# A change to a kernel

A Trainium2 kernel in raw Bass. Each change is traced through the code before it is run; then its result is given, and at the end why.

## The inputs

The reference program's inputs, by name, type and shape:

~~~text
x: float32 [32, 128, 128]
ctx_1024: float32 [32, 128, 128]
L0_xattn_Wi_w: float32 [8, 384]
L0_xattn_Wi_b: float32 [8]
L0_xattn_Wf_w: float32 [8, 384]
L0_xattn_Wf_b: float32 [8]
L0_xattn_gn_w: float32 [128]
L0_xattn_gn_b: float32 [128]
L0_ffn_gate_w: float32 [128, 8]
L0_ffn_w1: float32 [8, 128, 512]
L0_ffn_w2: float32 [8, 512, 128]
L1_xattn_w_q: float32 [128, 1024]
L1_xattn_w_k: float32 [128, 1024]
L1_xattn_w_v: float32 [128, 1024]
L1_xattn_w_o: float32 [1024, 128]
L1_ffn_Win: float32 [128, 64]
L1_ffn_bin_: float32 [64]
L1_ffn_W1: float32 [64, 16]
L1_ffn_b1: float32 [64, 16]
L1_ffn_W2: float32 [64, 16]
L1_ffn_b2: float32 [64]
L1_ffn_Wout: float32 [64, 128]
L1_ffn_bout: float32 [128]
~~~

## The kernel

This version passes the check below. Parts that the changes do not touch are left out, as marked.

~~~python
from contextlib import ExitStack
import concourse.bass as bass
from concourse import mybir
F32 = mybir.dt.float32
F32R = mybir.dt.float32r
BF16 = mybir.dt.bfloat16
U32 = mybir.dt.uint32
ALU = mybir.AluOpType
ACT = mybir.ActivationFunctionType
AX = mybir.AxisListType.X
P = 128
G = 4
T = G * P
H0, D0 = 8, 16
E0, F0 = 8, 512
FC = F0 // P
NU = E0 * FC
H1, D1 = 16, 64
HQ = 4
NK = (H1 // HQ) * G
MI = 8
ROW2 = 32
BIG = 1e30
UNIT_AT = [16, 18, 20, 22, 24, 26]
LAG = 3
HS_AT = {21: 0, 25: 1, 31: 2}
MLP_AT = 8
EPS = 1e-5
class Group:
    def __init__(self, base, off=0):
        self.base, self.off = base, off
    def count(self, per, n):
        return self.base * per + (self.off * per + n)
    def known(self):
        return isinstance(self.base, int)
    def shift(self, d):
        return Group(self.base, self.off + d)
class Signal:
    def __init__(self, sem, per):
        self.sem, self.per = sem, per
    def at(self, g, n=None):
        v = g.count(self.per, self.per if n is None else n)
        return max(v, 0) if isinstance(v, int) else v
class Chain:
    def __init__(self, signal, eng):
        self.s, self.eng = signal, eng
    def begin(self, g):
        self.g, self.n = g, 0
    def link(self, ins):
        self.n += 1
        ins.then_inc(self.s.sem, 1)
        self.eng.wait_ge(self.s.sem, self.s.at(self.g, self.n))
    def end(self):
        assert self.n == self.s.per, (self.n, self.s.per)
def build(nc, x, ctx_in, Wi_w, Wi_b, Wf_w, Wf_b, gn_w, gn_b, gate_w, w1, w2, w_q, w_k, w_v, w_o,
          Win, bin_, W1, b1, W2, b2, Wout, bout, out):
    NG = x.shape[0] // G
# ... lines 58 to 60 left out
    with ExitStack() as es:
        def sb(name, shape, dt=F32):
            return es.enter_context(nc.sbuf_tensor(name, shape, dt))
        def sig(name, per):
            return Signal(es.enter_context(nc.semaphore(name)), per)
        bank = [es.enter_context(nc.psum_tensor(f"bank{i}", [P, T], F32)) for i in range(8)]
        UP = bank[0:3]
        YB = bank[3:5]
        TB = bank[5]
        XB = bank[6]
        HB = bank[7]
        PTB = [XB, UP[2]]
        KB = [[UP[1], UP[0], UP[2], UP[0]]] + [[UP[1], UP[0], TB, UP[2]]] * 3
# ... lines 74 to 85 left out
        wgc = sb("wgc", [P, ROW2 * 2])
        gbias = sb("gbias", [ROW2 * 2, 1])
        gnw = sb("gnw", [P, P])
        gnb = sb("gnb", [P, P])
        wgate = sb("wgate", [P, E0])
        w1h, w1l = sb("w1h", [P, E0, F0], F32R), sb("w1l", [P, E0, F0], F32R)
        w2h, w2l = sb("w2h", [P, NU, P], F32R), sb("w2l", [P, NU, P], F32R)
        wqk_h, wqk_l = sb("wqk_h", [P, H1, P], F32R), sb("wqk_l", [P, H1, P], F32R)
        wvo_h, wvo_l = sb("wvo_h", [P, H1, P], F32R), sb("wvo_l", [P, H1, P], F32R)
        f_in = sb("f_in", [P, MI * P])
        f_bias = sb("f_bias", [P, MI])
        f_out = sb("f_out", [P, MI, P])
        f_last = sb("f_last", [P, P])
        x0, c0 = sb("x0", [P, G, P]), sb("c0", [P, G, P])
        xh = sb("xh", [P, G, P])
        xhT, cT = sb("xhT", [P, G, P]), sb("cT", [P, G, P])
        caug = sb("caug", [P, G, H0, D0 + 1])
        irow, frow = sb("irow", [H0, T]), sb("frow", [H0, T])
        trow = sb("trow", [H0, T])
        acat = sb("acat", [P, T])
        mhl = sb("mhl", [ROW2 * 2, G, P], F32R)
        acol, emd = sb("acol", [P, G, H0]), sb("emd", [P, G, H0])
        work = sb("work", [P, 5632])
        qm = work[:, 0:2048].rearrange("p (n h i) -> p n h i", n=2, h=H0)
        ex = work[:, 2048:3072].rearrange("p (n h i) -> p n h i", n=2, h=4)
        pr = work[:, 3072:4608].rearrange("p (n h i) -> p n h i", n=3, h=HQ)
        pts = work[:, 4608:5632].rearrange("p (n h i) -> p n h i", n=2, h=HQ)
        hs = sb("hs", [P, G * H0, D0 + 1])
        hn = sb("hn", [P, G * H0, D0])
        hq = work[:, 2048:2560].rearrange("p (r d) -> p r d", d=D0)
        sm = sb("sm", [P, 8, 32])
        stats = [sm[:, 6:8, :].rearrange("p a r -> p (a r)")[:, 6 * G * i:6 * G * i + 6 * G].rearrange("p (b s) -> p b s", s=6)
                 for i in range(2)]
        mv = [sb(f"mv{i}", [P, G, 2]) for i in range(4)]
        rstd = [sb(f"rstd{i}", [P, 32 if i == 4 else G]) for i in range(5)]
        x1, x2, x3 = sb("x1", [P, G, P]), sb("x2", [P, G, P]), sb("x3", [P, G, P])
        xh2T = sb("xh2T", [P, G, P])
        x2h, x2l = sb("x2h", [P, T], F32R), sb("x2l", [P, T], F32R)
        logit = sb("logit", [P, G, E0])
        top = sb("top", [P, G, 8])
        topi = sb("topi", [P, G, 8], U32)
        topf = sb("topf", [P, G, 2])
        pe12 = sb("pe12", [P, 4, G])
        comb = sb("comb", [P, 3, G, E0])
        chl = sb("chl", [ROW2 * 2, T], F32R)
        cb = sb("cb", [P, 2, T])
        yacc = sb("yacc", [P, G, P])
        ytmp = sb("ytmp", [P, 2, T])
        uh = sb("uh", [P, HQ, T], F32R)
        ul = sb("ul", [P, HQ, T], F32R)
        cA = sb("cA", [P, G, P])
        cTh, cTl = sb("cTh", [P, G, P], F32R), sb("cTl", [P, G, P], F32R)
        xg = sb("xg", [P, G, P])
        x3h, x3l = sb("x3h", [P, G, P], F32R), sb("x3l", [P, G, P], F32R)
        vv = [cb[:, 0, :], cb[:, 1, :], ytmp[:, 0, :], ytmp[:, 1, :]]
        pm = sb("pm", [P, 3, 3, HQ])
        xh4T = work[:, 3072:3584]
        fh = work[:, 4608:5632].rearrange("p (n t) -> p n t", n=2)
        res = sb("res", [P, G, P])
        x3b = res
        gate_in = es.enter_context(nc.semaphore("gate_in"))
        affine_in = es.enter_context(nc.semaphore("affine_in"))
        set_pool = es.enter_context(nc.semaphore("set_pool"))
        blank = es.enter_context(nc.semaphore("blank"))
        stage_in = [es.enter_context(nc.semaphore(f"stage_in{i}")) for i in range(6)]
        stage_hi = es.enter_context(nc.semaphore("stage_hi"))
        stage_lo = es.enter_context(nc.semaphore("stage_lo"))
        qk_in = es.enter_context(nc.semaphore("qk_in"))
        vo_in = es.enter_context(nc.semaphore("vo_in"))
        dve_first = es.enter_context(nc.semaphore("dve_first"))
        gates_folded = es.enter_context(nc.semaphore("gates_folded"))
        fold_in = es.enter_context(nc.semaphore("fold_in"))
        set_pe = es.enter_context(nc.semaphore("set_pe"))
        set_act = es.enter_context(nc.semaphore("set_act"))
        set_dve = es.enter_context(nc.semaphore("set_dve"))
        ffn_in = es.enter_context(nc.semaphore("ffn_in"))
        ffn_fold = es.enter_context(nc.semaphore("ffn_fold"))
        ffn_pe = es.enter_context(nc.semaphore("ffn_pe"))
        zeroed = es.enter_context(nc.semaphore("zeroed"))
# ... lines 165 to 192 left out
        ca_turned, cth_ready, ctl_ready = sig("ca_turned", 1), sig("cth_ready", 1), sig("ctl_ready", 1)
        xh3_ready, xh3_turned = sig("xh3_ready", 1), sig("xh3_turned", 1)
        x3h_ready, x3l_ready = sig("x3h_ready", 1), sig("x3l_ready", 1)
        u_done, uh_ready, ul_ready = sig("u_done", H1), sig("uh_ready", H1), sig("ul_ready", H1)
        v_done, v_ready = sig("v_done", NK), sig("v_ready", NK)
        a_done, a_max, p_exp = sig("a_done", NK), sig("a_max", NK), sig("p_exp", NK)
        r_ready, p_ready = sig("r_ready", NK), sig("p_ready", NK)
        pt_done, pts_ready, pv_done = sig("pt_done", NK), sig("pts_ready", NK), sig("pv_done", NK)
        x3_ready, x3b_ready = sig("x3_ready", 1), sig("x3b_ready", 1)
        xh4_ready, xh4_turned, xh4T_ready = sig("xh4_ready", 1), sig("xh4_turned", 1), sig("xh4T_ready", 1)
        fu_done, fh_ready, fd_done = sig("fu_done", MI), sig("fh_ready", MI), sig("fd_done", MI)
        res_ready = sig("res_ready", 1)
        selw = ytmp[0:ROW2 * 2, :, :].rearrange("p a (h i) -> p (a h) i", i=P)
        w1row = x1[:, :, :].rearrange("p b d -> p (b d)"), x2[:, :, :].rearrange("p b d -> p (b d)")
        yrow = yacc[:, :, :].rearrange("p b d -> p (b d)")
        win_s, wout_s, b2_rep = yrow[:, 0:64], yrow[0:64, 64:192], yrow[0:64, 192:320]
        bout_row, b2_col = yrow[:, 320:448], yrow[0:64, 448:449]
        bin_c, w1_c, b1_c, w2_c = (logit[:, i, :] for i in range(4))
        wT = work[:, 2048:4096]
# ... lines 212 to 215 left out
        JB = [YB[0], YB[1], UP[2], HB]
# ... lines 217 to 219 left out
        def joined(t, q):
            return t[:, :, :].rearrange("p (i two) d -> p two i d", two=2)[:, q % 2, 4 * (q // 2):4 * (q // 2) + 4]
        def expert_part(e, w1_, w2_):
            if e % 2 == 0:
                return w1_[:, e // 2, :]
            return w2_[:, FC * (e // 2):FC * (e // 2) + FC, :].rearrange("p c d -> p (c d)")
        block = es.enter_context(nc.Block())
        def pick(v, g):
            if g.known():
                return v[g.base + g.off]
            return v[bass.ds(g.base + g.off, 1)].rearrange("o s b d -> (o s) b d")
        def load(sp, signal, dst, src, g):
            sp.dma_start(dst[:, :, :], pick(src, g)).then_inc(signal.sem, 16)
        def store(sp, g):
            sp.dma_start(pick(out_g, g), res[:, :, :]).then_inc(stored.sem, 16)
        def run(body, prologue, epilogue, eng):
            prologue()
            body(Group(0), True, False)
            with eng.Fori(1, NG - 1) as g:
                body(Group(g), True, True)
            body(Group(NG - 1), False, True)
            epilogue(Group(NG - 1))
# ... lines 242 to 284 left out
            def finish(g):
                sp.wait_ge(res_ready.sem, res_ready.at(g))
                store(sp, g)
            def body(g, more, prev):
                if more:
                    sp.wait_ge(x1_ready.sem, x1_ready.at(g))
                    load(sp, x_in, x0, x_g, g.shift(1))
                    sp.wait_ge(caug_ready.sem, caug_ready.at(g))
                    sp.wait_ge(c_turned.sem, c_turned.at(g))
                    load(sp, c_in, c0, c_g, g.shift(1))
                sp.wait_ge(ca_turned.sem, ca_turned.at(g.shift(-1)))
                load(sp, ca_in, cA, c_g, g)
                if prev:
                    finish(g.shift(-1))
# ... lines 299 to 327 left out
            def rsqrt(i, g, var):
                n = var.shape[-1]
                r = rstd[i][:, 0:n]
                pool.wait_ge(ln_var[i].sem, ln_var[i].at(g))
                gp.tensor_tensor(r, var, eps_col[:, 0:n], ALU.add).then_inc(pool_ln[i].sem, 1)
                pool.wait_ge(pool_ln[i].sem, pool_ln[i].at(g))
                gp.tensor_tensor(r, r, neg_half[:, 0:n], ALU.pow).then_inc(ln_rstd[i].sem, 1)
            def masked_queries(g, b):
                if b == 0:
                    pool.wait_ge(xhT_ready.sem, xhT_ready.at(g))
                if b >= 2:
                    pool.wait_ge(s_done.sem, s_done.at(g, 2 * (b - 2) + 2))
                else:
                    pool.wait_ge(s_done.sem, s_done.at(g.shift(-1)))
                gp.tensor_tensor(qm[:, b % 2], xhT[:, b, :].unsqueeze(1).to_broadcast([P, H0, P]),
                                 headmask[:, :].unsqueeze(2).to_broadcast([P, H0, P]),
                                 ALU.mult).then_inc(qm_ready.sem, 1)
            def head_rstd(g, part):
                if part == 0:
                    pool.wait_ge(ln_var[4].sem, ln_var[4].at(g))
                    gp.tensor_tensor(rstd[4][:], sm[:, 5, :], eps_col[:], ALU.add).then_inc(pool_ln[4].sem, 1)
                    pool.wait_ge(pool_ln[4].sem, pool_ln[4].at(g))
                r = rstd[4][:, 8 * part:8 * part + 8]
                gp.tensor_tensor(r, r, neg_half[:, 0:8], ALU.pow).then_inc(ln_rstd[4].sem, 1)
            hb = hn[:].rearrange("p (b h) d -> p b (h d)", b=G)
            row = lambda t: t[:, :].unsqueeze(1).to_broadcast([P, G, P])
            def affine(g):
                pool.wait_ge(hn_scaled.sem, hn_scaled.at(g.shift(-1)))
                gp.tensor_tensor(hb, hb, row(gnw), ALU.mult).then_inc(pool_gn.sem, 1)
                pool.wait_ge(pool_gn.sem, pool_gn.at(g.shift(-1), 1))
                gp.tensor_tensor(hb, hb, row(gnb), ALU.add).then_inc(pool_gn.sem, 1)
            def residual0(g):
                pool.wait_ge(pool_gn.sem, pool_gn.at(g.shift(-1), 2))
                pool.wait_ge(x2_ready.sem, x2_ready.at(g.shift(-1)))
                gp.tensor_tensor(x1[:], hb, x0[:], ALU.add).then_inc(x1_ready.sem, 1)
            def expert_sum(g, e):
                pool.wait_ge(ymul.sem, ymul.at(g, e + 1))
                if e >= 2:
                    pool.wait_ge(yadd.sem, yadd.at(g, e - 1))
                gp.tensor_tensor(yacc[:, :, :].rearrange("p b d -> p (b d)"),
                                 yacc[:, :, :].rearrange("p b d -> p (b d)"), ytmp[:, e % 2, :],
                                 ALU.add).then_inc(yadd.sem, 1)
            def experts(g, more):
                n = g.shift(1)
                if more:
                    rsqrt(0, n, mv[0][:, :, 1])
                    masked_queries(n, 0)
                expert_sum(g, 1)
                if more:
                    masked_queries(n, 1)
                for e in range(2, E0 - 1):
                    expert_sum(g, e)
                    if more and e in (3, 4):
                        masked_queries(n, e - 1)
# ... lines 382 to 404 left out
            def body(g, more, prev):
                experts(g, more)
                attention(g, more)
            def prologue():
                g = Group(0)
                rsqrt(0, g, mv[0][:, :, 1])
                pool.wait_ge(set_pe, n_joined(2, 3))
                for b in range(G):
                    masked_queries(g, b)
                for part in range(4):
                    head_rstd(g, part)
                rsqrt(1, g, mv[1][:, :, 1])
            run(body, prologue, lambda g: None, pool)
        @block.scalar
        def _(act):
            sc = nc.scalar
            act.preload_act_table_set("natural_log_exp_and_others")
            def turned_weights(w, half):
                act.wait_ge(set_pe, n_turned(w, half))
                dst = wT[:, 1024 * (w % 2) + 512 * half:1024 * (w % 2) + 512 * half + 512]
                sc.activation(dst, UP[half][:, :], ACT.Copy).then_inc(set_act, 1)
            def joined_high(w, q):
                act.wait_ge(set_pe, n_joined(w, q))
                sc.activation(joined(wqk_h if w == 1 else wvo_h, q), JB[q][:, :].rearrange("p (i d) -> p i d", i=4),
                              ACT.Copy, scale=D1 ** -0.5 if w == 1 else 1.0).then_inc(set_act, 1)
            def expert_high(e):
                act.wait_ge(stage_in[e % 6], 16 * (e // 6 + 1))
                sc.activation(expert_part(e, w1h, w2h), stage[e % 6], ACT.Copy).then_inc(stage_hi, 1)
            flat = lambda t: t[:].rearrange("p b d -> p (b d)")
            def queries(g):
                act.wait_ge(xh1_turned.sem, xh1_turned.at(g))
                act.wait_ge(s_done.sem, s_done.at(g.shift(-1)))
                sc.activation(flat(xhT), TB[:, :], ACT.Copy).then_inc(xhT_ready.sem, 1)
            def contexts(g):
                act.wait_ge(c_turned.sem, c_turned.at(g))
                act.wait_ge(h_done.sem, h_done.at(g.shift(-1)))
                sc.activation(flat(cT), TB[:, :], ACT.Copy).then_inc(cT_ready.sem, 1)
                sc.activation(caug[:, :, :, 0:D0], c0[:, :, :].rearrange("p b (h d) -> p b h d", h=H0),
                              ACT.Copy).then_inc(caug_ready.sem, 1)
            def gates(g):
                act.wait_ge(gates_done.sem, gates_done.at(g))
                act.wait_ge(dve_rows.sem, dve_rows.at(g.shift(-1)))
                sc.activation(frow[:], TB[ROW2:ROW2 + H0, :], ACT.Identity,
                              bias=gbias[ROW2:ROW2 + H0, :]).then_inc(act_gates.sem, 1)
                sc.activation(irow[:], TB[0:H0, :], ACT.Identity, bias=gbias[0:H0, :]).then_inc(gates_read.sem, 1)
            def softplus(g):
                act.wait_ge(act_gates.sem, act_gates.at(g, 1))
                sc.activation(trow[:], frow[:], ACT.Abs).then_inc(act_gates.sem, 1)
                act.wait_ge(act_gates.sem, act_gates.at(g, 2))
                sc.activation(trow[:], trow[:], ACT.Exp, scale=-1.0).then_inc(act_gates.sem, 1)
                act.wait_ge(act_gates.sem, act_gates.at(g, 3))
                sc.activation(trow[:], trow[:], ACT.Ln, bias=1.0).then_inc(softplus_ready.sem, 1)
            def columns(g):
                act.wait_ge(acat_turned.sem, acat_turned.at(g))
                act.wait_ge(x1_ready.sem, x1_ready.at(g.shift(-1)))
                tb = TB[:, :].rearrange("p (b r) -> p b r", b=G)
                sc.activation(acol[:], tb[:, :, 0:H0], ACT.Copy)
                sc.activation(emd[:], tb[:, :, ROW2:ROW2 + H0], ACT.Exp, scale=-1.0).then_inc(acol_ready.sem, 1)
            def decayed(g, k):
                act.wait_ge(e_added.sem, e_added.at(g, k + 1))
                sc.activation(ex[:, k % 2], ex[:, k % 2], ACT.Exp).then_inc(e_exp.sem, 1)
            def head_outputs(g, b):
                act.wait_ge(h_done.sem, h_done.at(g, 2 * b + 2))
                sc.activation(hs[:, H0 * b:H0 * b + H0, :].rearrange("p h d -> p (h d)"),
                              HB[:, 0:H0 * (D0 + 1)], ACT.Copy).then_inc(hs_ready.sem, 1)
            def tokens2(g):
                act.wait_ge(xh2_turned.sem, xh2_turned.at(g))
                sc.activation(flat(xh2T), TB[:, :], ACT.Copy).then_inc(xh2T_ready.sem, 1)
            def logits(g):
                act.wait_ge(logits_done.sem, logits_done.at(g))
                sc.activation(logit[:].rearrange("p b e -> p (b e)"), TB[:, 0:G * E0], ACT.Copy).then_inc(logits_read.sem, 1)
            def top_weight(g):
                act.wait_ge(top_diff.sem, top_diff.at(g))
                sc.activation(pe12[:, 1, :], pe12[:, 0, :], ACT.Exp).then_inc(top_exp.sem, 1)
            def tokens4(g):
                act.wait_ge(xh4_turned.sem, xh4_turned.at(g))
                sc.activation(xh4T, TB[:, :], ACT.Copy).then_inc(xh4T_ready.sem, 1)
            def mlp_inner(g, c, bank=XB):
                act.wait_ge(fu_done.sem, fu_done.at(g, c + 1))
                if c >= 2:
                    act.wait_ge(fd_done.sem, fd_done.at(g, c - 1))
                sc.activation(fh[:, c % 2, :], bank[:, :], ACT.Relu,
                              bias=f_bias[:, c:c + 1]).then_inc(fh_ready.sem, 1)
            def inner_high(g, u):
                act.wait_ge(up_done.sem, up_done.at(g, u + 1))
                if u >= 4:
                    act.wait_ge(down_done.sem, down_done.at(g, u - 3))
                sc.activation(uh[:, u % 4, :], UP[u % 3][:, :], ACT.Relu).then_inc(hh_ready.sem, 1)
            def experts(g, more, prev):
                n, p = g.shift(1), g.shift(-1)
                for u in range(NU):
# ... lines 496 to 498 left out
                    if u % FC == 1:
# ... lines 500 to 502 left out
                        else:
                            act.wait_ge(ymul.sem, ymul.at(g.shift(-1)))
                        sc.activation(cb[:, e % 2, :], TB[:, :], ACT.Copy).then_inc(cb_ready.sem, 1)
                    if prev:
                        if u == 7:
# ... lines 508 to 527 left out
                    if u == 30:
                        act.wait_ge(ca_turned.sem, ca_turned.at(g))
                        sc.activation(flat(cTh), TB[:, :], ACT.Copy).then_inc(cth_ready.sem, 1)
            def attention(g, more):
                n = g.shift(1)
                def key_side(h):
                    act.wait_ge(u_done.sem, u_done.at(g, h + 1))
                    sc.activation(uh[:, h % HQ, :], KB[h // HQ][h % HQ][:, :], ACT.Copy).then_inc(uh_ready.sem, 1)
                def exponentials(k):
                    act.wait_ge(a_max.sem, a_max.at(g, k + 1))
                    if k >= 3:
                        act.wait_ge(pt_done.sem, pt_done.at(g, k - 2))
                    for i in range(HQ):
                        last = sc.activation(pr[:, k % 3, i, :], YB[k % 2][:, P * i:P * i + P], ACT.Exp,
                                             bias=pm[:, k % 3, 0, i:i + 1], accum_out=pm[:, k % 3, 1, i:i + 1])
                    last.then_inc(p_exp.sem, 1)
                def turned(k):
                    act.wait_ge(pt_done.sem, pt_done.at(g, k + 1))
                    if k >= 2:
                        act.wait_ge(pv_done.sem, pv_done.at(g, k - 1))
                    sc.activation(pts[:, k % 2].rearrange("p h i -> p (h i)"), PTB[k % 2][:, :],
                                  ACT.Copy).then_inc(pts_ready.sem, 1)
                def values(k):
                    act.wait_ge(v_done.sem, v_done.at(g, k + 1))
                    sc.activation(vv[k % 4], UP[1][:, :],
                                  ACT.Copy).then_inc(v_ready.sem, 1)
# ... lines 554 to 581 left out
            def body(g, more, prev):
                experts(g, more, prev)
                attention(g, more)
# ... lines 585 to 618 left out
            def epilogue(g):
                tokens4(g)
                for c in range(MI):
                    mlp_inner(g, c, (XB, UP[0])[c % 2])
            run(body, prologue, epilogue, act)
        @block.vector
        def _(dve):
# ... lines 626 to 628 left out
            def joined_low(w, q):
                dve.wait_ge(set_act, n_joined(w, q))
                hi, lo = (wqk_h, wqk_l) if w == 1 else (wvo_h, wvo_l)
                v.scalar_tensor_tensor(joined(lo, q), JB[q][:, :].rearrange("p (i d) -> p i d", i=4),
                                       D1 ** -0.5 if w == 1 else 1.0, joined(hi, q),
                                       ALU.mult, ALU.subtract).then_inc(set_dve, 1)
            def expert_low(e):
                dve.wait_ge(stage_hi, e + 1)
                v.tensor_tensor(expert_part(e, w1l, w2l), stage[e % 6], expert_part(e, w1h, w2h),
                                ALU.subtract).then_inc(stage_lo, 1)
            def fold_mlp():
                dve.wait_ge(ffn_in, 16 * 25)
                v.tensor_copy(b2_rep, b2_col.to_broadcast([64, P])).then_inc(ffn_fold, 1)
                v.tensor_tensor(bin_c, bin_c, w1_c, ALU.mult).then_inc(ffn_fold, 1)
                for n in range(2):
                    v.tensor_tensor(f_in[:, 512 * n:512 * n + 512].rearrange("p (m i) -> p m i", i=16),
                                    win_s[:, 32 * n:32 * n + 32].unsqueeze(2).to_broadcast([P, 32, 16]),
                                    w1row[n].rearrange("p (m i) -> p m i", i=16), ALU.mult)
                v.tensor_tensor(f_out[:], f_out[:], w2_c.unsqueeze(2).to_broadcast([P, MI, P]), ALU.mult)
                dve.wait_ge(ffn_fold, 2)
                v.tensor_tensor(f_bias[:], bin_c, b1_c, ALU.add).then_inc(ffn_fold, 1)
            flat = lambda t: t[:].rearrange("p b d -> p (b d)")
            def moments(i, g, src):
                ch = ln_chain[i]
                ch.begin(g)
                for b in range(G):
                    last = v.bn_stats(stats[i % 2][:, b, :], src[:, b, :])
                ch.link(last)
                v.memset(spare[:, :], 0.0)
                for b in range(G):
                    last = v.bn_aggr(mv[i][:, b, :], stats[i % 2][:, b, :])
                last.then_inc(ln_var[i].sem, 1)
            def normalise(i, g, src, dst, ready):
                dve.wait_ge(ln_rstd[i].sem, ln_rstd[i].at(g))
                for b in range(G):
                    last = v.tensor_scalar(dst[:, b, :], src[:, b, :], mv[i][:, b, 0:1],
                                           rstd[i][:, b:b + 1], ALU.subtract, ALU.mult)
                last.then_inc(ready.sem, 1)
            def moments0(g):
                dve.wait_ge(x_in.sem, x_in.at(g))
                moments(0, g, x0)
            def normalise0(g):
                dve.wait_ge(xh2_turned.sem, xh2_turned.at(g.shift(-1)))
                normalise(0, g, x0, xh, xh1_ready)
            def gate_rows(g, part):
# ... lines 674 to 679 left out
                elif part == 1:
                    rows.link(v.tensor_tensor(acat[0:H0, :], irow[:], frow[:], ALU.subtract))
                    rows.link(v.tensor_tensor_scan(trow[:], drop[:], acat[0:H0, :], 0.0, ALU.add, ALU.max))
                    v.tensor_tensor(acat[ROW2:ROW2 + H0, :], frow[:], trow[:], ALU.add).then_inc(acat_ready.sem, 1)
                else:
                    dve.wait_ge(d_done.sem, d_done.at(g.shift(-1)))
# ... lines 686 to 689 left out
                    rows.end()
            def decay(g, k, bank=XB):
                b, hf = k // 2, k % 2
                if k == 0:
                    dve.wait_ge(acol_ready.sem, acol_ready.at(g))
                dve.wait_ge(d_done.sem, d_done.at(g, k + 1))
                dve.wait_ge(h_done.sem, h_done.at(g, k - 1))
                v.tensor_tensor(ex[:, k % 2], bank[:, :].rearrange("p (h i) -> p h i", h=4),
                                acol[:, b, 4 * hf:4 * hf + 4].unsqueeze(2).to_broadcast([P, 4, P]),
                                ALU.add).then_inc(e_added.sem, 1)
            def weigh(g, k, bank=XB):
                dve.wait_ge(s_done.sem, s_done.at(g, k + 1))
                dve.wait_ge(e_exp.sem, e_exp.at(g, k + 1))
                v.tensor_tensor(ex[:, k % 2], bank[:, :].rearrange("p (h i) -> p h i", h=4),
                                ex[:, k % 2], ALU.mult).then_inc(c_done.sem, 1)
            def head_norm(g, part):
                R = G * H0
# ... lines 707 to 739 left out
            def moments1(g):
                dve.wait_ge(x1_ready.sem, x1_ready.at(g))
                moments(1, g, x1)
            def normalise1(g):
                dve.wait_ge(xh1_turned.sem, xh1_turned.at(g))
                normalise(1, g, x1, xh, xh2_ready)
            def split_tokens(g):
                dve.wait_ge(xh2T_ready.sem, xh2T_ready.at(g))
                dve.wait_ge(up_done.sem, up_done.at(g.shift(-1)))
                v.tensor_copy(x2h[:], flat(xh2T)).then_inc(dve_split.sem, 1)
                dve.wait_ge(dve_split.sem, dve_split.at(g))
                v.tensor_tensor(x2l[:], flat(xh2T), x2h[:], ALU.subtract).then_inc(x2hl_ready.sem, 1)
            def choose(g, part):
                wide2 = lambda ap: ap.unsqueeze(2).to_broadcast([P, G, E0])
                if part == 0:
# ... lines 755 to 760 left out
                    v.memset(spare[:, :], 0.0)
                    v.tensor_tensor(pe12[:, 0, :], top[:, :, 1], top[:, :, 0], ALU.subtract).then_inc(top_diff.sem, 1)
                    for b in range(G):
                        last = v.max_index(topi[:, b, :], top[:, b, :], logit[:, b, :])
# ... lines 765 to 768 left out
                else:
# ... lines 770 to 776 left out
                    dve.wait_ge(comb_turned.sem, comb_turned.at(g.shift(-1)))
                    v.tensor_tensor(comb[:, 2], comb[:, 0], comb[:, 1], ALU.add).then_inc(comb_ready.sem, 1)
            def expert_rows(g):
                dve.wait_ge(comb_turned.sem, comb_turned.at(g))
                dve.wait_ge(cb_done.sem, cb_done.at(g.shift(-1)))
                v.tensor_copy(chl[0:E0, :], TB[0:E0, :]).then_inc(dve_chl.sem, 1)
                dve.wait_ge(dve_chl.sem, dve_chl.at(g))
                v.tensor_tensor(chl[ROW2:ROW2 + E0, :], TB[0:E0, :], chl[0:E0, :],
                                ALU.subtract).then_inc(chl_ready.sem, 1)
            def residual3(g):
                dve.wait_ge(pv_done.sem, pv_done.at(g))
                v.tensor_tensor(flat(x3), HB[:, :], flat(x2), ALU.add).then_inc(x3_ready.sem, 1)
            def moments3(g):
                dve.wait_ge(x3_ready.sem, x3_ready.at(g))
                moments(3, g, x3)
            def normalise3(g):
                dve.wait_ge(xh3_turned.sem, xh3_turned.at(g))
                normalise(3, g, x3, xg, xh4_ready)
            def result(g):
                dve.wait_ge(fd_done.sem, fd_done.at(g))
                dve.wait_ge(x3b_ready.sem, x3b_ready.at(g))
                v.tensor_tensor(flat(res), HB[:, :], flat(x3b), ALU.add).then_inc(res_ready.sem, 1)
            def experts(g, more, prev):
                n, p = g.shift(1), g.shift(-1)
                def scale_out(e):
                    dve.wait_ge(down_done.sem, down_done.at(g, FC * e + FC))
                    dve.wait_ge(cb_ready.sem, cb_ready.at(g, e + 1))
                    if e == 0:
                        dve.wait_ge(y_turned.sem, y_turned.at(g.shift(-1)))
                        dst = flat(yacc)
                    else:
# ... lines 808 to 811 left out
                        dst = ytmp[:, e % 2, :]
                    v.tensor_tensor(dst, YB[e % 2][:, :], cb[:, e % 2, :], ALU.mult).then_inc(ymul.sem, 1)
                for u in range(NU):
                    dve.wait_ge(hh_ready.sem, hh_ready.at(g, u + 1))
                    v.scalar_tensor_tensor(ul[:, u % 4, :], UP[u % 3][:, :], 0.0, uh[:, u % 4, :],
                                           ALU.max, ALU.subtract).then_inc(hl_ready.sem, 1)
                    if u % FC == FC - 1 and u > FC:
                        scale_out(u // FC - 1)
                    if prev:
                        if u == 1:
                            residual3(p)
                        elif u == 2:
                            moments3(p)
                        elif u == 5:
                            normalise3(p)
                        elif u == MLP_AT + MI + 1:
                            result(p)
                    if more:
                        if u == 4:
                            moments0(n)
                        elif u == 6:
                            normalise0(n)
                        elif 12 <= u <= 14:
                            gate_rows(n, u - 12)
                        if u - 1 in UNIT_AT:
# ... lines 837 to 841 left out
                    if u == 30:
                        dve.wait_ge(cth_ready.sem, cth_ready.at(g))
                        v.tensor_tensor(flat(cTl), TB[:, :], flat(cTh), ALU.subtract).then_inc(ctl_ready.sem, 1)
                scale_out(E0 - 1)
                dve.wait_ge(ymul.sem, ymul.at(g))
                dve.wait_ge(yadd.sem, yadd.at(g, E0 - 2))
                v.tensor_tensor(flat(yacc), flat(yacc), ytmp[:, (E0 - 1) % 2, :], ALU.add).then_inc(yadd.sem, 1)
            def attention(g, more):
                n = g.shift(1)
                def key_side(h):
                    dve.wait_ge(uh_ready.sem, uh_ready.at(g, h + 1))
                    v.tensor_tensor(ul[:, h % HQ, :], KB[h // HQ][h % HQ][:, :], uh[:, h % HQ, :],
                                    ALU.subtract).then_inc(ul_ready.sem, 1)
                def row_max(k):
                    s = YB[k % 2][:, :].rearrange("p (h j) -> p h j", h=HQ)
                    dve.wait_ge(a_done.sem, a_done.at(g, k + 1))
                    if k >= 3:
                        dve.wait_ge(p_exp.sem, p_exp.at(g, k - 2))
                    v.reduce_max(pm[:, k % 3, 0, :], s, AX, negate=True).then_inc(a_max.sem, 1)
                def values(k):
                    dve.wait_ge(v_done.sem, v_done.at(g, k + 1))
                    if k >= 4:
                        dve.wait_ge(pv_done.sem, pv_done.at(g, k - 3))
                    v.tensor_copy(vv[k % 4], UP[1][:, :]).then_inc(v_ready.sem, 1)
                def row_scale(k):
                    dve.wait_ge(p_exp.sem, p_exp.at(g, k + 1))
                    v.reciprocal(pm[:, k % 3, 2, :], pm[:, k % 3, 1, :]).then_inc(r_ready.sem, 1)
# ... lines 869 to 872 left out
                dve.wait_ge(y_turned.sem, y_turned.at(g))
                v.tensor_tensor(flat(x2), TB[:, :], flat(x1), ALU.add).then_inc(x2_ready.sem, 1)
                dve.wait_ge(x2_ready.sem, x2_ready.at(g))
                moments(2, g, x2)
# ... lines 877 to 914 left out
            def body(g, more, prev):
                experts(g, more, prev)
                attention(g, more)
            def prologue():
# ... lines 919 to 931 left out
                dve.wait_ge(gate_in, 16 * 4)
                v.tensor_tensor(wg[:, P:2 * P], wg[:, P:2 * P], wg[:, 2 * P:3 * P], ALU.add).then_inc(gates_folded, 1)
                dve.wait_ge(set_pool, 4)
                v.tensor_copy(ident_bf[:], ident[:])
# ... lines 936 to 955 left out
                dve.wait_ge(ffn_pe, 1)
                v.tensor_tensor(f_last[:], UP[2][:, 0:P], bout_row, ALU.add).then_inc(ffn_fold, 1)
                dve.wait_ge(affine_in, 16 * 3)
                for b in range(G):
                    finish_heads(g, b)
                moments1(g)
                normalise1(g)
                split_tokens(g)
                choose(g, 0)
                choose(g, 1)
                expert_rows(g)
            def epilogue(g):
                residual3(g)
                moments3(g)
                normalise3(g)
                result(g)
            run(body, prologue, epilogue, dve)
        @block.tensor
        def _(pe):
            def split(o, lh, ll, rh, rl, start, stop):
                pe.matmul(o, lh, rh, start=start, stop=False)
                pe.matmul(o, lh, rl, start=False, stop=False)
                return pe.matmul(o, ll, rh, start=False, stop=stop)
            def turn(src, signal):
                for b in range(G):
                    last = pe.transpose(TB[:, P * b:P * b + P], src[:, b, :], ident[:])
                last.then_inc(signal.sem, 1)
            def turn_gates():
                pe.wait_ge(gates_folded, 1)
                pe.wait_ge(set_pool, 2)
                pe.transpose(TB[:, 0:64], wg[:, 0:P], ident[0:64, 0:64])
                pe.transpose(TB[:, 64:128], wg[:, P:2 * P], ident[0:64, 0:64]).then_inc(set_pe, 1)
            def turn_weights(w, half):
                if w < 2:
                    pe.wait_ge(qk_in, 16 * 2)
                else:
                    pe.wait_ge(vo_in, 16 * 3)
                if w:
                    pe.wait_ge(set_act, n_turned(w - 1, half))
                for i in range(4):
                    col = 512 * half + P * i
                    last = pe.transpose(UP[half][:, P * i:P * i + P], proj_s[w][:, col:col + P], ident[:])
                last.then_inc(set_pe, 1)
# ... lines 999 to 1015 left out
            def gates(g):
                pe.wait_ge(cT_ready.sem, cT_ready.at(g))
                pe.matmul(TB[0:64, :], wgx[:], flat(xhT), start=True, stop=False)
                pe.matmul(TB[0:64, :], wgc[:], flat(cT), start=False, stop=True).then_inc(gates_done.sem, 1)
            def turn_rows(g):
                pe.wait_ge(acat_ready.sem, acat_ready.at(g))
                for b in range(G):
                    last = pe.transpose(TB[:, P * b:P * b + P], acat[:, P * b:P * b + P], ident[:])
                last.then_inc(acat_turned.sem, 1)
            def decay(g, k, bank=XB):
                b, hf = k // 2, k % 2
                if k == 0:
                    pe.wait_ge(dve_rows.sem, dve_rows.at(g))
                pe.matmul(bank[:, :], ident_bf[:], causal[:, :].unsqueeze(1).to_broadcast([P, 4, P]),
                          start=True, stop=True)
                for i in range(4):
                    last = pe.matmul(bank[:, P * i:P * i + P], sel[:, 4 * hf + i, :], mhl[:, b, :],
                                     start=False, stop=True, skip_group_check=True)
                last.then_inc(d_done.sem, 1)
            def scores0(g, k, bank=XB):
                b, hf = k // 2, k % 2
                pe.wait_ge(qm_ready.sem, qm_ready.at(g, b + 1))
                pe.matmul(bank[:, :], cT[:, b, :], qm[:, b % 2, 4 * hf:4 * hf + 4, :].rearrange("p h i -> p (h i)"),
                          start=True, stop=True).then_inc(s_done.sem, 1)
            def decay_after(g, k):
                pe.wait_ge(c_done.sem, c_done.at(g, k))
                decay(g, k)
            def scores_after(g, k):
                pe.wait_ge(e_added.sem, e_added.at(g, k + 1))
                scores0(g, k)
            def outputs(g, k):
                b, hf = k // 2, k % 2
                pe.wait_ge(c_done.sem, c_done.at(g, k + 1))
                pe.wait_ge(caug_ready.sem, caug_ready.at(g))
                if hf == 0:
                    pe.wait_ge(hs_ready.sem, hs_ready.at(g, b))
                for i in range(4):
                    h = 4 * hf + i
                    last = pe.matmul(HB[:, h * (D0 + 1):(h + 1) * (D0 + 1)], ex[:, k % 2, i, :],
                                     caug[:, b, h, :], start=True, stop=True)
                last.then_inc(h_done.sem, 1)
            def logits(g):
                pe.wait_ge(xh2T_ready.sem, xh2T_ready.at(g))
                for b in range(G):
                    last = pe.matmul(TB[:, E0 * b:E0 * b + E0], xh2T[:, b, :], wgate[:], start=True, stop=True)
                last.then_inc(logits_done.sem, 1)
            def turn_choice(g):
                pe.wait_ge(logits_read.sem, logits_read.at(g))
                pe.wait_ge(comb_ready.sem, comb_ready.at(g))
                for b in range(G):
                    last = pe.transpose(TB[0:E0, P * b:P * b + P], comb[:, 2, b, :], ident[:])
                last.then_inc(comb_turned.sem, 1)
            def inner(g, c, bank=XB, alone=True):
                if c == 0:
                    pe.wait_ge(xh4T_ready.sem, xh4T_ready.at(g))
                elif alone:
                    pe.wait_ge(fh_ready.sem, fh_ready.at(g, c))
                pe.matmul(bank[:, :], f_in[:, P * c:P * c + P], xh4T, start=True,
                          stop=True).then_inc(fu_done.sem, 1)
            def outer(g, c):
                pe.wait_ge(fh_ready.sem, fh_ready.at(g, c + 1))
                for b in range(G):
                    last = pe.matmul(HB[:, P * b:P * b + P], fh[:, c % 2, P * b:P * b + P], f_out[:, c, :],
                                     start=(c == 0 and b == 0), stop=(c == MI - 1), skip_group_check=True)
                last.then_inc(fd_done.sem, 1)
            def up(g, u):
                e, c = u // FC, u % FC
                if u >= 3:
                    pe.wait_ge(hl_ready.sem, hl_ready.at(g, u - 2))
                cols = slice(P * c, P * c + P)
                split(UP[u % 3][:, :], w1h[:, e, cols], w1l[:, e, cols], x2h[:], x2l[:],
                      True, True).then_inc(up_done.sem, 1)
            def experts(g, more, prev):
                n, p = g.shift(1), g.shift(-1)
                def spread(e):
# ... lines 1091 to 1099 left out
                    elif more and e == 4:
                        pe.wait_ge(acol_ready.sem, acol_ready.at(n))
                    pe.matmul(TB[:, :], sel[:, e, :], chl[:, :], start=True, stop=True).then_inc(cb_done.sem, 1)
                def down(u):
                    e, c = u // FC, u % FC
                    pe.wait_ge(hl_ready.sem, hl_ready.at(g, u + 1))
                    if c == 0 and e >= 2:
                        pe.wait_ge(ymul.sem, ymul.at(g, e - 1))
                    split(YB[e % 2][:, :], w2h[:, u, :], w2l[:, u, :], uh[:, u % 4, :], ul[:, u % 4, :],
                          c == 0, c == FC - 1).then_inc(down_done.sem, 1)
                for u in range(NU + 3):
# ... lines 1111 to 1116 left out
                    if prev:
                        if u == 7:
                            pe.wait_ge(xh4_ready.sem, xh4_ready.at(p))
                            pe.wait_ge(cb_ready.sem, cb_ready.at(g, 2))
                            turn(xg, xh4_turned)
                        if MLP_AT <= u < MLP_AT + MI:
                            inner(p, u - MLP_AT)
                        if MLP_AT < u <= MLP_AT + MI:
                            outer(p, u - MLP_AT - 1)
                    if more:
                        if u == 8:
                            pe.wait_ge(xh1_ready.sem, xh1_ready.at(n))
                            if prev:
                                pe.wait_ge(xh4T_ready.sem, xh4T_ready.at(p))
                            else:
                                pe.wait_ge(cb_ready.sem, cb_ready.at(g, 2))
                            turn(xh, xh1_turned)
                        elif u == 9:
                            pe.wait_ge(c_in.sem, c_in.at(n))
                            pe.wait_ge(cb_ready.sem, cb_ready.at(g, 3))
                            turn(c0, c_turned)
                        elif u == 10:
                            gates(n)
# ... lines 1140 to 1160 left out
            def attention(g, more, prev):
                n = g.shift(1)
                def key_side(h):
                    if h == 0:
                        pe.wait_ge(ctl_ready.sem, ctl_ready.at(g))
                        pe.wait_ge(hl_ready.sem, hl_ready.at(g))
                    elif h == HQ - 1:
                        pe.wait_ge(ul_ready.sem, ul_ready.at(g, 2))
                    elif h >= HQ and h % HQ == 0:
                        pe.wait_ge(v_ready.sem, v_ready.at(g, h))
                    elif h >= HQ and h % HQ == HQ - 1:
                        pe.wait_ge(pts_ready.sem, pts_ready.at(g, h - 2 * HQ + 1))
                    split(KB[h // HQ][h % HQ][:, :], wqk_h[:, h, :], wqk_l[:, h, :], flat(cTh), flat(cTl),
                          True, True).then_inc(u_done.sem, 1)
                def scores(k):
                    q, b = k // G, k % G
# ... lines 1177 to 1187 left out
                def values(k):
                    q, b = k // G, k % G
                    if k:
                        pe.wait_ge(v_ready.sem, v_ready.at(g, k))
                    if k == 0:
                        pe.wait_ge(ul_ready.sem, ul_ready.at(g, 1))
                    elif k % HQ == 0:
                        pe.wait_ge(ul_ready.sem, ul_ready.at(g, k + 1))
                    cols = slice(HQ * q, HQ * q + HQ)
                    split(UP[1][:, :].rearrange("p (h j) -> p h j", h=HQ), cTh[:, b, :], cTl[:, b, :],
                          wvo_h[:, cols, :], wvo_l[:, cols, :], True, True).then_inc(v_done.sem, 1)
                def turn_probs(k):
                    pe.wait_ge(p_ready.sem, p_ready.at(g, k + 1))
                    if k >= 2:
                        pe.wait_ge(pts_ready.sem, pts_ready.at(g, k - 1))
                    if k % HQ == 1:
                        pe.wait_ge(ul_ready.sem, ul_ready.at(g, min(HQ * (k // HQ + 2), H1)))
                    for i in range(HQ):
                        last = pe.transpose(PTB[k % 2][:, P * i:P * i + P], pr[:, k % 3, i, :], ident[:])
                    last.then_inc(pt_done.sem, 1)
# ... lines 1208 to 1273 left out
            def body(g, more, prev):
                experts(g, more, prev)
                attention(g, more, prev)
# ... lines 1277 to 1320 left out
            def epilogue(g):
                pe.wait_ge(xh4_ready.sem, xh4_ready.at(g))
                turn(xg, xh4_turned)
                for c in range(MI + 1):
                    if c < MI:
                        if c >= 2:
                            pe.wait_ge(fh_ready.sem, fh_ready.at(g, c - 1))
                        inner(g, c, (XB, UP[0])[c % 2], alone=False)
                    if c >= 1:
                        outer(g, c - 1)
            run(body, prologue, epilogue, pe)
_INS = ['x', 'ctx_1024', 'L0_xattn_Wi_w', 'L0_xattn_Wi_b', 'L0_xattn_Wf_w', 'L0_xattn_Wf_b', 'L0_xattn_gn_w',
# ... lines 1333 to 1335 left out
def kernel(**inputs):
# ... lines 1337 to 1342 left out
    for name in _INS:
        a = _np.ascontiguousarray(inputs[name])
        arrays[f"in_{name}_dram"] = a
        args.append(nc.dram_tensor(f"in_{name}_dram", a.shape, _mybir.dt.from_np(a.dtype), kind="ExternalInput").ap())
    shape = arrays["in_x_dram"].shape
    args.append(nc.dram_tensor("out_0_dram", shape, _mybir.dt.float32, kind="ExternalOutput").ap())
# ... lines 1349 to 1352 left out
~~~

## The check

Each version is built for the chip and then run in the instruction-level simulator with its race detector on. The run must end, and the outputs must be finite and agree with the reference within bounds. A version can fail by a data race, a semaphore race, a deadlock, NaN or inf, wrong values, a read of memory that it has not written, or a refusal by the build. The simulator fills memory that was never written with NaN and refuses most reads of bytes that still belong to an earlier tile.

## Change 1, to the kernel above

~~~diff
--- before.py
+++ after.py
@@ -92,7 +92,7 @@
         w2h, w2l = sb("w2h", [P, NU, P], F32R), sb("w2l", [P, NU, P], F32R)
         wqk_h, wqk_l = sb("wqk_h", [P, H1, P], F32R), sb("wqk_l", [P, H1, P], F32R)
         wvo_h, wvo_l = sb("wvo_h", [P, H1, P], F32R), sb("wvo_l", [P, H1, P], F32R)
-        f_in = sb("f_in", [P, MI * P])
+        f_inh, f_inl = sb("f_inh", [P, MI * P], F32R), sb("f_inl", [P, MI * P], F32R)
         f_bias = sb("f_bias", [P, MI])
         f_out = sb("f_out", [P, MI, P])
         f_last = sb("f_last", [P, P])
@@ -111,7 +111,7 @@
         pr = work[:, 3072:4608].rearrange("p (n h i) -> p n h i", n=3, h=HQ)
         pts = work[:, 4608:5632].rearrange("p (n h i) -> p n h i", n=2, h=HQ)
         hs = sb("hs", [P, G * H0, D0 + 1])
-        hn = sb("hn", [P, G * H0, D0])
+        hn = work[:, 512:1024].rearrange("p (r d) -> p r d", d=D0)
         hq = work[:, 2048:2560].rearrange("p (r d) -> p r d", d=D0)
         sm = sb("sm", [P, 8, 32])
         stats = [sm[:, 6:8, :].rearrange("p a r -> p (a r)")[:, 6 * G * i:6 * G * i + 6 * G].rearrange("p (b s) -> p b s", s=6)
@@ -119,7 +119,7 @@
         mv = [sb(f"mv{i}", [P, G, 2]) for i in range(4)]
         rstd = [sb(f"rstd{i}", [P, 32 if i == 4 else G]) for i in range(5)]
         x1, x2, x3 = sb("x1", [P, G, P]), sb("x2", [P, G, P]), sb("x3", [P, G, P])
-        xh2T = sb("xh2T", [P, G, P])
+        xh2T = work[:, 0:512].rearrange("p (b d) -> p b d", b=G)
         x2h, x2l = sb("x2h", [P, T], F32R), sb("x2l", [P, T], F32R)
         logit = sb("logit", [P, G, E0])
         top = sb("top", [P, G, 8])
@@ -139,7 +139,7 @@
         x3h, x3l = sb("x3h", [P, G, P], F32R), sb("x3l", [P, G, P], F32R)
         vv = [cb[:, 0, :], cb[:, 1, :], ytmp[:, 0, :], ytmp[:, 1, :]]
         pm = sb("pm", [P, 3, 3, HQ])
-        xh4T = work[:, 3072:3584]
+        xh4h, xh4l = (t[:, :, :].rearrange("p b d -> p (b d)") for t in (x3h, x3l))
         fh = work[:, 4608:5632].rearrange("p (n t) -> p n t", n=2)
         res = sb("res", [P, G, P])
         x3b = res
@@ -199,7 +199,8 @@
         r_ready, p_ready = sig("r_ready", NK), sig("p_ready", NK)
         pt_done, pts_ready, pv_done = sig("pt_done", NK), sig("pts_ready", NK), sig("pv_done", NK)
         x3_ready, x3b_ready = sig("x3_ready", 1), sig("x3b_ready", 1)
-        xh4_ready, xh4_turned, xh4T_ready = sig("xh4_ready", 1), sig("xh4_turned", 1), sig("xh4T_ready", 1)
+        xh4_ready, xh4_turned, xh4h_ready = sig("xh4_ready", 1), sig("xh4_turned", 1), sig("xh4h_ready", 1)
+        xh4l_ready = sig("xh4l_ready", 1)
         fu_done, fh_ready, fd_done = sig("fu_done", MI), sig("fh_ready", MI), sig("fd_done", MI)
         res_ready = sig("res_ready", 1)
         selw = ytmp[0:ROW2 * 2, :, :].rearrange("p a (h i) -> p (a h) i", i=P)
@@ -478,7 +479,7 @@
                 sc.activation(pe12[:, 1, :], pe12[:, 0, :], ACT.Exp).then_inc(top_exp.sem, 1)
             def tokens4(g):
                 act.wait_ge(xh4_turned.sem, xh4_turned.at(g))
-                sc.activation(xh4T, TB[:, :], ACT.Copy).then_inc(xh4T_ready.sem, 1)
+                sc.activation(xh4h, TB[:, :], ACT.Copy).then_inc(xh4h_ready.sem, 1)
             def mlp_inner(g, c, bank=XB):
                 act.wait_ge(fu_done.sem, fu_done.at(g, c + 1))
                 if c >= 2:
@@ -641,12 +642,22 @@
                 v.tensor_copy(b2_rep, b2_col.to_broadcast([64, P])).then_inc(ffn_fold, 1)
                 v.tensor_tensor(bin_c, bin_c, w1_c, ALU.mult).then_inc(ffn_fold, 1)
                 for n in range(2):
-                    v.tensor_tensor(f_in[:, 512 * n:512 * n + 512].rearrange("p (m i) -> p m i", i=16),
-                                    win_s[:, 32 * n:32 * n + 32].unsqueeze(2).to_broadcast([P, 32, 16]),
-                                    w1row[n].rearrange("p (m i) -> p m i", i=16), ALU.mult)
+                    prod = w1row[n].rearrange("p (m i) -> p m i", i=16)
+                    last = v.tensor_tensor(prod, win_s[:, 32 * n:32 * n + 32].unsqueeze(2).to_broadcast([P, 32, 16]),
+                                           prod, ALU.mult)
+                last.then_inc(ffn_fold, 1)
                 v.tensor_tensor(f_out[:], f_out[:], w2_c.unsqueeze(2).to_broadcast([P, MI, P]), ALU.mult)
-                dve.wait_ge(ffn_fold, 2)
-                v.tensor_tensor(f_bias[:], bin_c, b1_c, ALU.add).then_inc(ffn_fold, 1)
+                v.tensor_tensor(f_bias[:], bin_c, b1_c, ALU.add)
+                dve.wait_ge(ffn_fold, 3)
+                for n in range(2):
+                    last = v.tensor_copy(f_inh[:, 512 * n:512 * n + 512], w1row[n])
+                last.then_inc(ffn_fold, 1)
+                dve.wait_ge(ffn_fold, 4)
+                for n in range(2):
+                    cols = slice(512 * n, 512 * n + 512)
+                    last = v.tensor_tensor(f_inl[:, cols], w1row[n], f_inh[:, cols], ALU.subtract)
+                last.then_inc(ffn_fold, 1)
+                dve.wait_ge(ffn_fold, 5)
             flat = lambda t: t[:].rearrange("p b d -> p (b d)")
             def moments(i, g, src):
                 ch = ln_chain[i]
@@ -792,6 +803,9 @@
             def normalise3(g):
                 dve.wait_ge(xh3_turned.sem, xh3_turned.at(g))
                 normalise(3, g, x3, xg, xh4_ready)
+            def tokens4(g):
+                dve.wait_ge(xh4h_ready.sem, xh4h_ready.at(g))
+                v.tensor_tensor(xh4l, TB[:, :], xh4h, ALU.subtract).then_inc(xh4l_ready.sem, 1)
             def result(g):
                 dve.wait_ge(fd_done.sem, fd_done.at(g))
                 dve.wait_ge(x3b_ready.sem, x3b_ready.at(g))
@@ -824,6 +838,8 @@
                             moments3(p)
                         elif u == 5:
                             normalise3(p)
+                        elif u == 7:
+                            tokens4(p)
                         elif u == MLP_AT + MI + 1:
                             result(p)
                     if more:
@@ -968,6 +984,7 @@
                 residual3(g)
                 moments3(g)
                 normalise3(g)
+                tokens4(g)
                 result(g)
             run(body, prologue, epilogue, dve)
         @block.tensor
@@ -1067,11 +1084,11 @@
                 last.then_inc(comb_turned.sem, 1)
             def inner(g, c, bank=XB, alone=True):
                 if c == 0:
-                    pe.wait_ge(xh4T_ready.sem, xh4T_ready.at(g))
+                    pe.wait_ge(xh4l_ready.sem, xh4l_ready.at(g))
                 elif alone:
                     pe.wait_ge(fh_ready.sem, fh_ready.at(g, c))
-                pe.matmul(bank[:, :], f_in[:, P * c:P * c + P], xh4T, start=True,
-                          stop=True).then_inc(fu_done.sem, 1)
+                cols = slice(P * c, P * c + P)
+                split(bank[:, :], f_inh[:, cols], f_inl[:, cols], xh4h, xh4l, True, True).then_inc(fu_done.sem, 1)
             def outer(g, c):
                 pe.wait_ge(fh_ready.sem, fh_ready.at(g, c + 1))
                 for b in range(G):
@@ -1127,7 +1144,7 @@
                         if u == 8:
                             pe.wait_ge(xh1_ready.sem, xh1_ready.at(n))
                             if prev:
-                                pe.wait_ge(xh4T_ready.sem, xh4T_ready.at(p))
+                                pe.wait_ge(xh4l_ready.sem, xh4l_ready.at(p))
                             else:
                                 pe.wait_ge(cb_ready.sem, cb_ready.at(g, 2))
                             turn(xh, xh1_turned)
~~~

### Trace

**Step 1. Hunks in order.**
- `f_in` (fp32, 4096 B per partition) becomes `f_inh` and `f_inl` (F32R, 4096 B each).
- `hn` moves to `work[:, 512:1024]`.
- `xh2T` moves to `work[:, 0:512]`.
- `xh4T` (`work[:, 3072:3584]`) becomes `xh4h`, `xh4l`, which are flat views of `x3h`, `x3l`.
- `xh4T_ready` becomes `xh4h_ready`, and `xh4l_ready` is new.
- ACT `tokens4` writes `xh4h`.
- `fold_mlp` forms the product in place in `w1row` (`x1`, `x2`), moves the `f_bias` add ahead of the next wait, drops that add's increment, then copies `f_inh` and subtracts into `f_inl`. `ffn_fold` gets new counts 3, 4, 5.
- DVE gets `tokens4`, called at u == 7 and in the epilogue.
- PE `inner` uses `split` with three matmuls and waits on `xh4l_ready`. `turn(xh)` at u == 8 waits on `xh4l_ready`.

**Step 2. Space.** `f_inl` adds 4096 B per partition. The old `hn` (32·16·4 = 2048 B) and `xh2T` (4·128·4 = 2048 B) leave. The net is 0 B, so the total stays as before.

**Step 3. Is `xh2T` in `qm[:, 0]` overwritten too early?** `qm` is `work[:, 0:2048]` with n = 2, so `qm[:, 0]` covers 0:1024 and holds both moved tiles. In `experts(g)`, `masked_queries(n, 0)` writes it after `xhT_ready.at(n)`. That follows `xh1_turned(n)`, which PE issues at u == 8 after `up(g, 0)`. Those matmuls need the split tokens, so DVE has read `xh2T` by then. The PE logits matmuls for g come before on the PE queue, and MATMULs complete in program order. The readers are therefore finished, and `turn(xh)` carries this to ACT and then to Pool.

**Step 4. Is `xh2T` written while `qm` is still being read?** `tokens2(g)` waits on `xh2_turned`, which needs `xh2_ready`, which needs `x1_ready`, which needs `hn` and all head outputs. Scores for k = 4 and 5, the last readers of `qm[:, 0]`, lie before those. From the second group on, `hn` is last read by `residual0`, whose `x1_ready` also precedes. Ordered.

**Step 5. `hn` writes.** They sit in `head_norm` and `finish_heads`, which are left out or partly left out, and in Pool's `affine`. Its square buffer `hq` lies on `ex[:, 0]`, and `head_rstd` uses all 32 rows in part 0, but the first write to `hn` cannot be placed from printed lines. Setup views such as `stage` are also left out. No verdict is taken from this.

**Step 6. `xh4h`/`xh4l` over `x3h`/`x3l`.** For group p, PE scores finish before `pv_done(p)`. `residual3(p)` waits on that, and `xg`, `xh4_turned` and ACT `tokens4` follow. The old contents are dead by then. The next writer of `x3h` is in attention(g), after PE has run `inner(p, 7)` at u = 15 and the turns behind it. The writer's own lines are left out, but its input comes through PE after u = 15.

**Step 7. Bank TB and possible deadlock.** PE turns `xg` at u == 7. ACT reads TB and increments `xh4h_ready`. DVE waits for that, reads TB, and increments `xh4l_ready`. PE waits for it before `turn(xh)` at u == 8, or in `inner` c == 0. ACT and DVE never read TB together here. PE at u = 7 needs `cb_ready.at(g, 2)`, and DVE at u = 7 has already given `hl_ready` 8, so no cycle appears in the printed part. ACT's exact place is left out. In the epilogue PE turns, ACT copies, DVE subtracts and PE goes on: it closes. `result` comes after `tokens4` on DVE, and `fd_done` needs `xh4l`, which is the right order.

**Step 8. `split` operands.** `f_inh`, `f_inl`, `xh4h`, `xh4l` are all F32R in SBUF. N is 512 fp32, which is one bank. start/stop are True, False, True over the three matmuls, and one increment comes from the last, so `fu_done` keeps 8 per group.

**Step 9. `fold_mlp`, first run, by hand.** After `ffn_in` the DVE queue is:
1. `b2_rep` copy, count 1.
2. `v.tensor_tensor(bin_c, bin_c, w1_c, ALU.mult).then_inc(ffn_fold, 1)`, count 2.
3. product n = 0.
4. product n = 1, count 3.
5. `f_out` multiply.
6. `v.tensor_tensor(f_bias[:], bin_c, b1_c, ALU.add)`.
7. `dve.wait_ge(ffn_fold, 3)`.

Does anything hold item 6 until item 2 has landed? Formerly `dve.wait_ge(ffn_fold, 2)` stood directly before the add. That line is deleted, and the replacement wait for 3 comes after the add. No wait lies between the write and read of `bin_c`. The Trainium skill, on the VectorE page, says its DRAIN does not make a same-engine read after write safe without a semaphore. It also measured that one intervening DVE op hides the staleness on silicon. Three ops intervene, so the values would probably be right on the chip, but no semaphore orders the pair for a race detector. The kernel's other dependent DVE pairs do carry such a wait: `dve_split`, `dve_chl`, `x3_ready`, `ffn_fold` 3 and 4 in the new lines.

**Step 10. Remaining pairs in `fold_mlp`.** The copy into `f_inh` waits for 3 and so covers the products. The subtraction waits for 4. These are ordered. In-place `prod` uses the same pattern for input and output.

**Step 11. Shifted counts.** `f_last` used to bring `ffn_fold` to 4 from the printed increments (1, 2, 3, then 4). Now it brings it to 6, and 4 is met by the `f_inh` copies. Any unseen wait for 4 meant for `f_last` would pass early. Any waiters on it would be in left-out lines, so this stays only a possible second danger.

**Step 12. Weighing.** The moved buffers, the TB handover and the space all hold where printed. The `f_bias` add reading `bin_c` with its wait removed is present on every schedule and comes during setup, before any group is processed. The forecast is a reported data race on `bin_c`. The doubt is whether the detector accepts same-queue order across intervening DVE instructions.

Verdict before the run: it fails with a data race (chance of passing: 27 in 100).

### Result

The version failed with a data race.

~~~text
RaceCondition: Single-core race (core 0)
READ(logit) without proper synchronization with prior op WRITE(logit) which is DVE instruction #86, but this READ is only synchronized with DVE instructions through #83.
Prior Instruction I-2061 : DVE TensorTensor out=[dt.float32@logit_set:[[32, 128], [1, 8]]] in=[dt.float32@logit_set:[[32, 128], [1, 8]], dt.float32@logit_set+8:[[32, 128], [1, 8]]] op=AluOpType.mult  update:S[ffn_fold]++1
Current Instruction I-2065 : DVE TensorTensor out=[dt.float32@f_bias_set:[[8, 128], [1, 8]]] in=[dt.float32@logit_set:[[32, 128], [1, 8]], dt.float32@logit_set+16:[[32, 128], [1, 8]]] op=AluOpType.add 
~~~

## Trying a fix

Step 9 found it: the reader I-2065 adds `bin_c` (in `logit`) into `f_bias`, synchronized only through DVE #83, while the writer I-2061 is #86. The repair restores the wait for `ffn_fold` 2 before the add, and the original counts, which also closes step 11's danger.

~~~diff
--- before.py
+++ after.py
@@ -161,4 +161,5 @@
         ffn_in = es.enter_context(nc.semaphore("ffn_in"))
         ffn_fold = es.enter_context(nc.semaphore("ffn_fold"))
+        fold_split = es.enter_context(nc.semaphore("fold_split"))
         ffn_pe = es.enter_context(nc.semaphore("ffn_pe"))
         zeroed = es.enter_context(nc.semaphore("zeroed"))
@@ -646,17 +647,18 @@
                     last = v.tensor_tensor(prod, win_s[:, 32 * n:32 * n + 32].unsqueeze(2).to_broadcast([P, 32, 16]),
                                            prod, ALU.mult)
-                last.then_inc(ffn_fold, 1)
+                last.then_inc(fold_split, 1)
                 v.tensor_tensor(f_out[:], f_out[:], w2_c.unsqueeze(2).to_broadcast([P, MI, P]), ALU.mult)
-                v.tensor_tensor(f_bias[:], bin_c, b1_c, ALU.add)
-                dve.wait_ge(ffn_fold, 3)
+                dve.wait_ge(fold_split, 1)
                 for n in range(2):
                     last = v.tensor_copy(f_inh[:, 512 * n:512 * n + 512], w1row[n])
-                last.then_inc(ffn_fold, 1)
-                dve.wait_ge(ffn_fold, 4)
+                last.then_inc(fold_split, 1)
+                dve.wait_ge(fold_split, 2)
                 for n in range(2):
                     cols = slice(512 * n, 512 * n + 512)
                     last = v.tensor_tensor(f_inl[:, cols], w1row[n], f_inh[:, cols], ALU.subtract)
-                last.then_inc(ffn_fold, 1)
-                dve.wait_ge(ffn_fold, 5)
+                last.then_inc(fold_split, 1)
+                dve.wait_ge(fold_split, 3)
+                dve.wait_ge(ffn_fold, 2)
+                v.tensor_tensor(f_bias[:], bin_c, b1_c, ALU.add).then_inc(ffn_fold, 1)
             flat = lambda t: t[:].rearrange("p b d -> p (b d)")
             def moments(i, g, src):
~~~

The add now starts only after the `bin_c` product has raised `ffn_fold` to 2. `fold_split` counts 1, 2, 3 for products, copies and subtractions. `ffn_fold` again reaches 3 at `f_bias` and 4 at `f_last`, so any unseen wait keeps its old meaning. The patch costs one more semaphore and no SBUF. The remaining doubt is a second fault behind the first, likely in the moved `hn` and `xh2T` or at the left-out place of ACT `tokens4`. Chance of passing: 80 in 100.

The patched version passed the check.

The pass shows that the race on `bin_c` is gone; the patched version was not run on a chip. The patch restores the wait for `ffn_fold` 2, and it also moves the add behind the three `fold_split` waits, which wait for DVE instructions later than the `bin_c` product. The run does not separate the two. The patch cures the fault and gives up no part of the split. It adds a little order: the add now follows the subtractions too. The wait for `ffn_fold` 2 directly before the add in its old place, ahead of the copies, should order the pair as it did before the change; that version was not run. That step 11's danger exists is a guess at left-out waiters, and no run tested `fold_split` alone.

## Why change 1 failed

The deciding rule is that a same-engine read after write on VectorE, with no explicit drain between, needs a semaphore; queue order with other instructions between does not satisfy the checker. It comes from the message and the Trainium skill's VectorE page. Before the change, `dve.wait_ge(ffn_fold, 2)` directly before the add protected the pair. That page also measured on trn2 that one intervening DVE op removes the stale read, so with three here likely only the checker objects.

The trace in hindsight. Step 9 decided it: it found the deleted wait and named `bin_c`. The result settles step 12's doubt: the detector does not accept queue order across intervening DVE instructions.

Step 8 is false in "start/stop are True, False, True": `split` gives start True, False, False and stop False, False, True. Its conclusion stands.

Steps 5, 6, 7 and 11 met left-out lines and said so. Step 12's "before any group is processed" rested on a call of `fold_mlp` that is not printed.

The failing run stopped at the `bin_c` race, and the patched version puts `f_last` back at count 4, so neither of these two runs tests step 11's second danger.

To carry over. When a change renumbers a semaphore chain and moves or removes a wait, list each instruction that the old wait protected. Check that a wait covering its producer still stands before it, even when both run on VectorE with other instructions between.
